# A change to a kernel

A Trainium2 kernel in raw Bass. Each change is traced through the code before it is run; then its result is given, and at the end why.

## The inputs

The reference program's inputs, by name, type and shape:

~~~text
x: float32 [4, 512, 128]
ctx_1024: float32 [4, 154, 128]
mask_BxS2_ff1: float32 [4, 154]
mask_Bx1xSxS2_ff0: float32 [4, 1, 512, 154]
L0_xattn_wq: float32 [128, 128]
L0_xattn_wk: float32 [128, 128]
L0_xattn_wv: float32 [128, 128]
L0_xattn_wo: float32 [128, 128]
L0_xattn_bo: float32 [128]
L0_xattn_ln_gamma: float32 [128]
L0_xattn_ln_beta: float32 [128]
L1_xattn_sa_wq: float32 [128, 128]
L1_xattn_sa_bq: float32 [128]
L1_xattn_sa_wk: float32 [128, 128]
L1_xattn_sa_bk: float32 [128]
L1_xattn_sa_wv: float32 [128, 128]
L1_xattn_sa_bv: float32 [128]
L1_xattn_sa_wo: float32 [128, 128]
L1_xattn_sa_bo: float32 [128]
L1_xattn_ca_wq: float32 [128, 128]
L1_xattn_ca_bq: float32 [128]
L1_xattn_ca_wk: float32 [128, 128]
L1_xattn_ca_bk: float32 [128]
L1_xattn_ca_wv: float32 [128, 128]
L1_xattn_ca_bv: float32 [128]
L1_xattn_ca_wo: float32 [128, 128]
L1_xattn_ca_bo: float32 [128]
L1_xattn_ln1_g: float32 [128]
L1_xattn_ln1_b: float32 [128]
L1_xattn_ln2_g: float32 [128]
L1_xattn_ln2_b: float32 [128]
L1_xattn_ln3_g: float32 [128]
L1_xattn_ln3_b: float32 [128]
L1_xattn_router_w: float32 [128, 8]
L1_xattn_router_b: float32 [8]
L1_xattn_e_w1: float32 [8, 128, 512]
L1_xattn_e_b1: float32 [8, 512]
L1_xattn_e_w2: float32 [8, 512, 128]
L1_xattn_e_b2: float32 [8, 128]
L2_xattn_ln1_g: float32 [128]
L2_xattn_ln1_b: float32 [128]
L2_xattn_ln2_g: float32 [128]
L2_xattn_ln2_b: float32 [128]
L2_xattn_ln3_g: float32 [128]
L2_xattn_ln3_b: float32 [128]
L2_xattn_a1_wq: float32 [128, 128]
L2_xattn_a1_wk: float32 [128, 128]
L2_xattn_a1_wv: float32 [128, 128]
L2_xattn_a1_wo: float32 [128, 128]
L2_xattn_a1_bo: float32 [128]
L2_xattn_a2_wq: float32 [128, 128]
L2_xattn_a2_wk: float32 [128, 128]
L2_xattn_a2_wv: float32 [128, 128]
L2_xattn_a2_wo: float32 [128, 128]
L2_xattn_a2_bo: float32 [128]
L2_xattn_ff_w1: float32 [128, 1024]
L2_xattn_ff_b1: float32 [1024]
L2_xattn_ff_w2: float32 [512, 128]
L2_xattn_ff_b2: float32 [128]
L2_xattn_d_q1: float32 [1]
L2_xattn_d_k1: float32 [1]
L2_xattn_d_v1: float32 [1]
L2_xattn_d_w1: float32 [1]
L2_xattn_d_q2: float32 [1]
L2_xattn_d_k2: float32 [1]
L2_xattn_d_v2: float32 [1]
L2_xattn_d_w2: float32 [1]
L3_xattn_ln1_w: float32 [128]
L3_xattn_ln2_w: float32 [128]
L3_xattn_Wq: float32 [128, 1024]
L3_xattn_Wk: float32 [128, 256]
L3_xattn_Wv: float32 [128, 256]
L3_xattn_Wo: float32 [1024, 128]
L3_xattn_Wgate: float32 [128, 512]
L3_xattn_Wup: float32 [128, 512]
L3_xattn_Wdown: float32 [512, 128]
~~~

## The kernel

This version passes the check below. Parts that the changes do not touch are left out, as marked.

~~~python
import concourse.bass as bass
import numpy as np
from concourse import mybir
from contextlib import ExitStack
B, TOKENS, CTX, D = 4, 512, 154, 128
P = 128
HEADS, HD = 16, 8
TILES = TOKENS // P
CTX_TAIL = CTX - P
GQ_HEADS, KV_HEADS, GQ_HD = 16, 4, 64
EXPERTS, FF = 8, 512
CH = FF // P
ROUND = 1.5 * 2.0 ** 23
HALF_ROUND = 1024.0
LOWEST = -1.0e30
STEPS = HEADS * 2
COLS = ["L1_xattn_sa_bq", "L1_xattn_sa_bk", "L1_xattn_ca_bq", "L1_xattn_ca_bk",
        "L0_xattn_ln_gamma", "L0_xattn_ln_beta", "L1_xattn_ln1_g", "L1_xattn_ln1_b", "L1_xattn_ln2_g",
        "L1_xattn_ln2_b", "L2_xattn_ln1_g", "L2_xattn_ln1_b", "L2_xattn_ln2_g", "L2_xattn_ln2_b",
        "L2_xattn_ln3_g", "L2_xattn_ln3_b", "L3_xattn_ln1_w", "L3_xattn_ln2_w"]
ROWS = ["L1_xattn_sa_bv", "L1_xattn_ca_bv", "L0_xattn_bo", "L1_xattn_sa_bo", "L1_xattn_ca_bo", "L2_xattn_a1_bo", "L2_xattn_a2_bo", "L2_xattn_ff_b2",
        "L0_xattn_ln_gamma", "L0_xattn_ln_beta", "L1_xattn_ln1_g", "L1_xattn_ln1_b", "L1_xattn_ln2_g",
        "L1_xattn_ln2_b", "L1_xattn_ln3_g", "L1_xattn_ln3_b"]
STEPS_SIZES = ["L2_xattn_d_q1", "L2_xattn_d_k1", "L2_xattn_d_v1", "L2_xattn_d_w1",
               "L2_xattn_d_q2", "L2_xattn_d_k2", "L2_xattn_d_v2", "L2_xattn_d_w2"]
class Attention:
    def __init__(self, index, name, cross, bias=False, masked=False, quant=0, causal=False, grouped=False):
        self.index, self.name, self.cross, self.bias, self.masked = index, name, cross, bias, masked
        self.quant, self.causal, self.grouped = quant, causal, grouped
        self.base = index * STEPS
        self.hT = (1, 2, 3, 5, 6, 8)[index]
        self.quant_base = (index - 3) * STEPS
        self.exact = index < 3
        self.lag = 3 if quant else 2
        if self.exact:
            self.steps = [(p, h) for h in range(HEADS) for p in range(2)]
        else:
            self.steps = [(p, h) for p in range(2) for h in range(HEADS)]
    def keys(self, p):
        return CTX if self.cross else (2 * P * (p + 1) if self.causal else TOKENS)
    def key_tiles(self, p):
        n = self.keys(p)
        return [(k, min(P, n - k * P)) for k in range((n + P - 1) // P)]
    def chunks(self, p):
        t, per = self.key_tiles(p), (4 if self.quant else 2)
        return [t[i:i + per] for i in range(0, len(t), per)]
    def units(self):
        out = []
        for g in range(GROUPS):
            if self.cross:
                out.append((g, None, [(1, 0, 0)]))
                out += [(g, h, [(0, 0, 0)]) for h in range(4 * g, 4 * g + 4)]
            else:
                for h in range(4 * g, 4 * g + 4):
                    out += [(g, h, [(0, 0, 0)]), (g, h, [(1, P, 0), (3, 3 * P, 3 * P)]), (g, h, [(2, 2 * P, 0)])]
        return out
GROUPS = HEADS // 4
Q_TERMS = [0, 0, 1, 0, 2, 1, 1, 2]
K_TERMS = [0, 1, 0, 2, 0, 1, 2, 1]
STACK = len(Q_TERMS) * HD
ATTNS = [Attention(0, "L0", cross=True, masked=True),
         Attention(1, "L1 self", cross=False, bias=True, causal=True),
         Attention(2, "L1 cross", cross=True, bias=True),
         Attention(3, "L2 self", cross=False, quant=1),
         Attention(4, "L2 cross", cross=True, quant=2),
         Attention(5, "L3", cross=True, masked=True, grouped=True)]
UNITS = {a.index: a.units() for a in ATTNS[:3]}
UNIT_BASE = {0: 0, 1: len(UNITS[0]), 2: len(UNITS[0]) + len(UNITS[1])}
ACT_STACKS = HEADS - 2
def columns(pieces):
    k, q, at = pieces[-1]
    return at + TOKENS - q
def count_chunks():
    number, copied, n, by = {}, [], 0, {"act": 0, "dve": 0}
    for a in ATTNS[3:]:
        for i, (p, _) in enumerate(a.steps):
            number[a.index, i] = list(range(n, n + len(a.chunks(p))))
            for _ in a.chunks(p):
                who = "act" if n % 2 and not a.quant else "dve"
                by[who] += 1
                copied.append((who, by[who]))
                n += 1
    return number, copied
CHUNK, COPIED = count_chunks()
POST_NORMS = ["L0_xattn_ln_gamma", "L1_xattn_ln1_g", "L1_xattn_ln2_g", "L1_xattn_ln3_g"]
POST_BIAS = ["L0_xattn_ln_beta", "L1_xattn_ln1_b", "L1_xattn_ln2_b", "L1_xattn_ln3_b"]
HT_SCALE = {2: "L0_xattn_ln_gamma", 3: "L1_xattn_ln1_g", 4: "L1_xattn_ln2_g", 5: "L2_xattn_ln1_g",
            6: "L2_xattn_ln2_g", 7: "L2_xattn_ln3_g", 8: "L3_xattn_ln1_w", 9: "L3_xattn_ln2_w"}
HT_BIAS = {2: "L0_xattn_ln_beta", 3: "L1_xattn_ln1_b", 4: "L1_xattn_ln2_b", 5: "L2_xattn_ln1_b",
           6: "L2_xattn_ln2_b", 7: "L2_xattn_ln3_b"}
SUM_BIAS = {1: "L0_xattn_bo", 2: "L1_xattn_sa_bo", 3: "L1_xattn_ca_bo", 5: "L2_xattn_a1_bo", 6: "L2_xattn_a2_bo",
            7: "L2_xattn_ff_b2"}
def build(nc, io, out):
    fp32, bf16, fp16, u32 = mybir.dt.float32, mybir.dt.bfloat16, mybir.dt.float16, mybir.dt.uint32
    ALU, ACT, AX = mybir.AluOpType, mybir.ActivationFunctionType, mybir.AxisListType
    ctx = ExitStack()
    with ctx:
        def sb(name, shape, dt=fp32):
            return ctx.enter_context(nc.sbuf_tensor(name, shape, dt))
        def sem(name):
            return ctx.enter_context(nc.semaphore(name))
        ident = sb("ident", [P, P])
        ident_half = sb("ident_half", [P, P], fp16)
        ident_bf = sb("ident_bf", [P, P], bf16)
        causalT = sb("causalT", [P, P], bf16)
        causal = sb("causal", [P, 2 * P], bf16)
# ... lines 107 to 154 left out
        mask_add = sb("mask_add", [P, TILES, CTX])
        k4_codes = sb("k4_codes", [P, 4, TOKENS], bf16)
        gq_qT = sb("gq_qT", [P, GQ_HEADS // 2, TOKENS])
        gq_o = sb("gq_o", [P, TILES, GQ_HEADS * GQ_HD])
# ... lines 159 to 171 left out
        top_rows = gq_v[:, :, :].rearrange("p a b -> p (a b)").bitcast(bf16).rearrange("p (a q) -> p a q", a=2)
        ones = sb("ones", [P, 4, P], bf16)
        ones_tail = sb("ones_tail", [P, 4, 32], bf16)
        v_wide = sb("v_wide", [P, TILES, 2, HEADS // 2 * (P + HD)])
# ... lines 176 to 189 left out
        turn = place.rearrange("p (a q) -> p a q", a=2)
        pT = k4_codes[:, :, :].rearrange("p a b -> p (a b)").bitcast(fp32).rearrange("p (a b q) -> p a b q", a=2, b=2)
        place = gq_o[:, 2:4, :].rearrange("p a b -> p (a b)").bitcast(bf16)
        pT_codes = place[:, 0:4 * TOKENS].rearrange("p (a b q) -> p a b q", a=2, b=TILES)
# ... lines 194 to 215 left out
        score = [ctx.enter_context(nc.psum_tensor(f"score{i}", [P, 2, 512], fp32)) for i in range(2)]
        trans = [ctx.enter_context(nc.psum_tensor(f"trans{i}", [P, 512], fp32)) for i in range(2)]
        acc = ctx.enter_context(nc.psum_tensor("acc", [P, 512], fp32))
        misc = ctx.enter_context(nc.psum_tensor("misc", [P, 512], fp32))
# ... lines 220 to 222 left out
        def one_bank(i, j):
            return score[i % 2][:, 0, j * CTX:(j + 1) * CTX]
# ... lines 225 to 308 left out
        def whole(t):
            return t[tuple(slice(None) for _ in t.shape)]
        def col(name):
            n = COLS.index(name)
            return cols[:, n:n + 1]
        def row_all(name):
            return rows[:, ROWS.index(name):ROWS.index(name) + 1, :].to_broadcast([P, TILES, D])
# ... lines 316 to 318 left out
        SEQUENCE_LOADS = 10
        def load_sequence(sp, one, arrived):
            col_dram = io["mask_BxS2_ff1"][one, :].rearrange("a k -> k a")
            for dst, src in [(x[:, :, :], x_dram[one, :, :, :].rearrange("a p t d -> p (a t) d")),
                             (ctx_in[:, 0, :], io["ctx_1024"][one, 0:P, :].rearrange("a p d -> p (a d)")),
                             (ctx_in[0:CTX_TAIL, 1, :], io["ctx_1024"][one, P:CTX, :].rearrange("a p d -> p (a d)")),
                             (pad_rep[:, :],
                              io["mask_BxS2_ff1"][one, :].rearrange("a k -> (a k)").partition_broadcast(P)),
                             (mask_add[:, :, :], mask_dram[one, :, :, :].rearrange("a p t k -> p (a t) k")),
                             (pad_col[:, 0:1], col_dram[0:P, :])] +\
                            [(pad_col[32 * j:32 * j + CTX_TAIL, 1:2], col_dram[P:CTX, :]) for j in range(4)]:
                sp.dma_start(dst, src).then_inc(arrived, 16)
        with nc.Block() as once:
# ... lines 332 to 337 left out
            for a, pre in enumerate(["L0_xattn_", "L1_xattn_sa_", "L1_xattn_ca_", "L2_xattn_a1_", "L2_xattn_a2_"]):
                for n, w in enumerate(["wq", "wk", "wv", "wo"]):
                    loads.append((attn_w[a][:, n, :], io[pre + w]))
            late_loads = [(e_b2, io["L1_xattn_e_b2"]), (e_w1, io["L1_xattn_e_w1"].rearrange("e d f -> d e f")),
                          (e_w2, io["L1_xattn_e_w2"].rearrange("e (c p) d -> p e c d", p=P)),
                          (ff_w1, io["L2_xattn_ff_w1"]),
                          (ff_w2, io["L2_xattn_ff_w2"].rearrange("(c p) d -> p c d", p=P)),
                          (gq_wv, io["L3_xattn_Wv"]), (gq_wo, io["L3_xattn_Wo"].rearrange("(c p) d -> p c d", p=P)),
                          (w_gate, io["L3_xattn_Wgate"]), (w_up, io["L3_xattn_Wup"]),
                          (w_down, io["L3_xattn_Wdown"].rearrange("(c p) d -> p c d", p=P))]
            late_weights = 16 * len(late_loads)
            @once.scalar
            def _(act):
                act.wait_ge(weights_in, 16 * len(loads))
                for dst, src in late_loads:
                    act.dma_start(whole(dst), src).then_inc(late_weights_in, 16)
            @once.sync
            def _(sp):
                for dst, src in loads:
                    sp.dma_start(dst if isinstance(dst, bass.AP) else whole(dst), src).then_inc(weights_in, 16)
                sp.wait_ge(ctx_in_cleared, 1)
                load_sequence(sp, bass.ds(0, 1), first_in)
                sp.wait_ge(first_in, SEQUENCE_LOADS * 16)
            @once.gpsimd
            def _(pool):
                nc.gpsimd.memset(ones[:, :, :], 0.0)
                nc.gpsimd.memset(ctx_in[:, :, :], 0.0)
                nc.gpsimd.memset(k4_codes[:, :, :], 0.0)
                nc.gpsimd.memset(pad_col[:, :], 1.0).then_inc(ctx_in_cleared, 1)
                nc.gpsimd.memset(gq_kT[:, :, :, :], 0.0)
                nc.gpsimd.memset(k_stack_ctx[:, :, :], 0.0)
                nc.gpsimd.memset(ctxT_tail4[:, :, :], 0.0)
                nc.gpsimd.memset(top_cols[:, :, :, :, :], 0.0)
                nc.gpsimd.memset(v_wide[:, :, :, :], 0.0).then_inc(cleared, 1)
                nc.gpsimd.memset(v_tail[:, :, :], 0.0).then_inc(cleared, 1)
                nc.gpsimd.memset(ones_tail[:, :, :], 0.0).then_inc(cleared, 1)
                pool.wait_ge(cleared, 3)
                wide = v_wide[:, :, :, :].rearrange("p t g (h c) -> p (t g) h c", c=P + HD)
                nc.gpsimd.memset(wide[:, :, :, P // 2:P // 2 + HD], 1.0)
            @once.vector
            def _(dve):
                for side, terms in (("q", Q_TERMS), ("k", K_TERMS)):
                    ins = nc.vector.memset(select[side][:, :, :], 0.0)
                ins.then_inc(select_cleared, 1)
                dve.wait_ge(weights_in, 16 * len(loads))
                dve.wait_ge(select_cleared, 1)
                dve.wait_ge(cleared, 3)
                for j in range(4):
                    nc.vector.memset(ones[32 * j:32 * j + 3, j, :], 1.0)
                    nc.vector.memset(ones_tail[32 * j:32 * j + 3, j, 0:CTX_TAIL], 1.0)
                for h in range(HEADS):
                    rows_h = slice(32 * (h % 4), 32 * (h % 4) + CTX_TAIL)
                    at = P // 2 + HD * (h % (HEADS // 2))
                    nc.vector.memset(v_tail[rows_h, h // 4, at:at + HD], 1.0)
                which = logits[:, :, :].rearrange("p a b -> p (a b)")
                nc.vector.tensor_reduce(which, ident[:, :].rearrange("p (c w) -> p w c", w=32), axis=AX.X, op=ALU.add)\
                    .then_inc(select_cleared, 1)
                dve.wait_ge(select_cleared, 2)
                for side, terms in (("q", Q_TERMS), ("k", K_TERMS)):
                    for n, part in enumerate(terms):
                        for two in range(2):
                            r = slice(32 * part, 32 * part + 32)
                            dst = select[side][r, two, :].rearrange("p (s n d) -> p s n d", s=2, d=HD)[:, :, n, :]
                            nc.vector.tensor_copy(
                                dst, which[r, 16 * two:16 * two + 16].rearrange("p (s d) -> p s d", d=HD))
                nc.vector.tensor_copy(ident_half[:, :], ident[:, :])
                nc.vector.tensor_copy(ident_bf[:, :], ident[:, :])
                nc.vector.tensor_copy(causal[:, :], causal_f[:, :])
                nc.vector.tensor_copy(causalT[:, :], causalT_f[:, :])
                nc.vector.memset(minus_half[:, :], -0.5).then_inc(out_written, 16)
                nc.vector.reciprocal(inv_sizes[:, :], sizes[:, :])
                for n, name in enumerate(["L1_xattn_sa_bq", "L1_xattn_ca_bq"]):
                    nc.vector.tensor_scalar(q_bias[:, n:n + 1], col(name), float(HD) ** -0.5, None, ALU.mult)
                for n in range(2):
                    q, k, vv, w = (sizes[:, 4 * n + i:4 * n + i + 1] for i in range(4))
                    nc.vector.tensor_scalar(exp_scale[:, n:n + 1], q, k, float(HD) ** -0.5, ALU.mult, ALU.mult)
                    nc.vector.tensor_scalar(out_scale[:, n:n + 1], vv, w, None, ALU.mult)
                half = GQ_HD // 2
                wq3 = gq_wq[:, :].rearrange("p (h d) -> p h d", d=GQ_HD)
                wqr = gq_wq_rot[:, :].rearrange("p (h d) -> p h d", d=GQ_HD)
                nc.vector.tensor_scalar(wqr[:, :, 0:half], wq3[:, :, half:], -1.0, None, ALU.mult)
                nc.vector.tensor_copy(wqr[:, :, half:], wq3[:, :, 0:half])
                wk3 = gq_wk_raw[:, :].rearrange("p (h d) -> p h d", d=GQ_HD)
                for twin in range(2):
                    nc.vector.tensor_copy(gq_wk[:, :, twin, :], wk3)
                    nc.vector.tensor_scalar(gq_wk_rot[:, :, twin, 0:half], wk3[:, :, half:], -1.0, None, ALU.mult)
                    nc.vector.tensor_copy(gq_wk_rot[:, :, twin, half:], wk3[:, :, 0:half])
        def copy_chunk(copy, s, c, tiles):
            full = [k for k, m in tiles if m == P]
            if full:
                ins = copy(pT[:, s % 2, full[0]:full[-1] + 1, :],
                           trans[c % 2][:, 0:2 * P * len(full)].rearrange("p (k q) -> p k q", q=2 * P))
            if len(full) < len(tiles):
                at = 2 * P * len(full)
                ins = copy(pT[0:CTX_TAIL, s % 2, tiles[-1][0], :], trans[c % 2][0:CTX_TAIL, at:at + 2 * P])
            return ins
        with nc.Fori(0, B) as b:
          with nc.Block() as block:
            @block.sync
            def _(sp):
                for a in ATTNS[:3]:
                    for n, side in enumerate("kq"):
                        sp.wait_ge(parts_ready, 2 * a.index + n + 1)
                        m = CTX if side == "k" and a.cross else TOKENS
                        for g in range(2, GROUPS):
                            for part in range(3):
                                sp.dma_start(fours[side][32 * part:32 * part + 32, g, 0:m],
                                             parts[side][32 * g:32 * g + 32, part, 0:m]).then_inc(four_moved[g], 16)
                sp.wait_ge(normed_ready, 9)
                sp.wait_ge(resid_ready, 8)
                load_sequence(sp, bass.ds((b + 1) % B, 1), next_in)
                sp.wait_ge(summed, 5)
                sp.dma_start(out_dram[bass.ds(b, 1), :, :, :].rearrange("a p t d -> p (a t) d"), y[:, :, :])\
                    .then_inc(out_written, 16)
                sp.wait_ge(next_in, SEQUENCE_LOADS * 16)
            @block.tensor
            def _(pe):
                def raise_tiles(src):
                    for t in range(TILES):
                        ins = nc.tensor.transpose(misc[:, t * P:(t + 1) * P], src[:, t, :], ident[:, :])
                    return ins
                def keep_clock(n):
                    for _ in range(n):
                        nc.tensor.matmul(trans[1][:, :], ident_bf[:, :], k4_codes[:, 0, :], start=True, stop=True)
                def raise_context(src, bank):
                    nc.tensor.transpose(bank[:, 0:P], src[:, 0, :], ident[:, :])
                    return nc.tensor.transpose(bank[:, P:CTX], src[0:CTX_TAIL, 1, :], ident[0:CTX_TAIL, 0:CTX_TAIL])
                def raise_normed(n):
                    pe.wait_ge(normed_ready, n)
                    raise_tiles(normed).then_inc(normedT_raised, 1)
                def project(a):
                    w = attn_w[a.index]
                    kv, n = (ctxT, CTX) if a.cross else (hT, TOKENS)
                    pe.wait_ge(hT_ready, a.hT)
                    def queries():
                        nc.tensor.matmul(misc[:, :], w[:, 0, :], hT[:, :], start=True, stop=True).then_inc(q_raised, 1)
                    if a.quant:
                        queries()
                    nc.tensor.matmul((trans[0] if a.exact else acc)[:, 0:n], w[:, 1, :], kv[:, 0:n], start=True, stop=True)\
                        .then_inc(k_raised, 1)
                    if a.exact:
                        queries()
                    if a.exact and a.cross:
                        nc.tensor.matmul(acc[:, 0:D], kv[:, 0:P], w[:, 2, :], start=True, stop=True)
                        ins = nc.tensor.matmul(acc[:, D:2 * D], ctxT_tail4[:, :, :].rearrange("p a k -> p (a k)"),
                                               w[:, 2, :], start=True, stop=True)
                    else:
                        bank = acc if a.exact else score[1][:, 1, :]
                        for k, m in a.key_tiles(1):
                            ins = nc.tensor.matmul(bank[0:m, k * D:(k + 1) * D], kv[:, k * P:k * P + m], w[:, 2, :],
                                                   start=True, stop=True)
                    ins.then_inc(v_raised, 1)
                    if a.exact:
                        keep_clock(0)
                def stack(a, n):
                    side, c, m = "kq"[n % 2], n // 2, CTX if n % 2 == 0 and a.cross else TOKENS
                    if n in (0, 4):
                        pe.wait_ge(four_ready, 2 * a.index + n // 4 + 1)
                    if n in (8, 12):
                        pe.wait_ge(four_moved[n // 4], 6 * 16 * (a.index + 1))
                    if n >= 6:
                        pe.wait_ge(stacked["act"], ACT_STACKS * a.index + n - 3)
                    bank = up_bank[n] if n < 4 else trans[n % 2]
                    nc.tensor.matmul(bank[:, 0:m], select[side][0:96, c % 2, :], fours[side][0:96, c // 2, 0:m],
                                     start=True, stop=True).then_inc(select_raised, 1)
                def scores(a, i):
                    p, h = a.steps[i]
                    n = a.keys(p)
                    if a.exact and i == 0:
                        pe.wait_ge(stacked["dve"], 2 * (a.index + 1))
                    if a.exact and i % 8 == 0:
                        pe.wait_ge(stacked["act"], ACT_STACKS * a.index + 2 + i // 2)
                    if i >= 2:
                        pe.wait_ge(top_ready if a.masked or a.exact else probs_ready, (a.base if a.masked or a.exact else a.quant_base) + i - 1)
                    for j in range(2):
                        t = 2 * p + j
                        dst = one_bank(i, j) if a.grouped else score[i % 2][:, j, 0:n]
                        if a.grouped:
                            q, k = gq_qT[:, h // 2, :], gq_kT[:, h % 2, h // (GQ_HEADS // KV_HEADS), :]
                        elif a.exact:
                            r = STACK * (h % 2)
                            q, k = q_stack[r:r + STACK, h // 2, :], (k_stack_ctx if a.cross else k_stack)[r:r + STACK, h // 2, :]
                        else:
                            r = 32 * (h // 4)
                            q, k = qT_codes[r:r + 32, :], k4_codes[r:r + 32, h % 4, :]
                        ins = nc.tensor.matmul(dst, q[:, t * P:(t + 1) * P], k[:, 0:n], start=True, stop=not a.causal)
                        if a.causal:
                            hidden = 2 * P if j == 0 else P
                            ins = nc.tensor.matmul(score[i % 2][:, j, n - hidden:n], ident_bf[:, :],
                                                   causal[:, 0:hidden], start=False, stop=True)
                    ins.then_inc(scores_ready, 1)
                def raise_tops(a, g):
                    pe.wait_ge(top_split, GROUPS * a.index + g + 1)
                    if g:
                        pe.wait_ge(top_rows_ready, GROUPS * a.index + g)
                    for t in range(TILES):
                        ins = nc.tensor.transpose(misc[:, :].bitcast(bf16)[:, t * P:(t + 1) * P],
                                                  top_cols[:, g % 2, t, :, :].rearrange("p j c -> p (j c)"),
                                                  ident_bf[:, :])
                    ins.then_inc(top_raised, 1)
                def scores_transposed(a, u):
# ... lines 539 to 544 left out
                    if u == 0 or UNITS[a.index][u - 1][0] != g:
                        pe.wait_ge(top_rows_ready, GROUPS * a.index + g + 1)
                    bank = trans[u % 2]
                    for k, q0, c0 in pieces:
                        n = TOKENS - q0
                        for j in (range(4) if head is None else [head % 4]):
# ... lines 551 to 555 left out
                            else:
                                dst = bank[:, c0:c0 + n]
                                keys = (k_stack_ctx if a.cross else k_stack)[r:r + STACK, h // 2, k * P:(k + 1) * P]
                                one = ones[:, j, :]
                            nc.tensor.matmul(dst, keys, q_stack[r:r + STACK, h // 2, q0:TOKENS], start=True, stop=False)
                            if a.causal:
                                nc.tensor.matmul(bank[:, c0:c0 + P], ident_bf[:, :], causalT[:, :],
                                                 start=False, stop=False)
                            ins = nc.tensor.matmul(dst, one, top_rows[:, g % 2, q0:TOKENS],
                                                   start=False, stop=True)
                    ins.then_inc(scoresT_ready, 1)
                def weigh_transposed(a, u):
# ... lines 568 to 608 left out
                def transposes(a, i):
# ... lines 610 to 614 left out
                    for c, tiles in zip(CHUNK[a.index, i], a.chunks(p)):
# ... lines 616 to 618 left out
                        for slot, (k, m) in enumerate(tiles):
                            for j in range(2):
                                at = slice((2 * slot + j) * P, (2 * slot + j + 1) * P)
                                if a.quant:
                                    ins = nc.tensor.transpose(trans[c % 2][:, :].bitcast(fp16)[0:m, at],
                                                              codes[:, i % 2, j, k * P:k * P + m], ident_half[:, :])
                                else:
                                    ins = nc.tensor.transpose(trans[c % 2][0:m, at],
                                                              probs[:, i % 2, j, k * P:k * P + m], ident[:, :])
                        ins.then_inc(chunk_raised, 1)
# ... lines 629 to 648 left out
                def grouped_out(s):
                    k = s // 2
                    pe.wait_ge(o_step_ready, s + 1)
                    if k:
                        pe.wait_ge(oT_ready, 2 + k)
                    p, c = k // 8, k % 8
                    for j in range(2):
                        ins = nc.tensor.transpose(out_bank[:, j * P:(j + 1) * P],
                                                  gq_o[:, 2 * p + j, c * P:(c + 1) * P], ident[:, :])
                    ins.then_inc(oT_raised, 1)
                    if k:
                        grouped_wo(k - 1)
                def grouped_wo(k):
                    p, c = k // 8, k % 8
                    pe.wait_ge(oT_ready, 2 + k + 1)
                    for j in range(2):
                        ins = nc.tensor.matmul(wo_bank[:, (2 * p + j) * D:(2 * p + j + 1) * D],
                                               gq_oT[:, c, (2 * p + j) * P:(2 * p + j + 1) * P], gq_wo[:, c, :],
                                               start=(k == 0 and j == 0), stop=(k == GQ_HEADS - 1 and j == 1))
                    if k == GQ_HEADS - 1:
                        ins.then_inc(wo_ready, 1)
                def attend(a):
                    if a.grouped:
                        pe.wait_ge(gq_q_ready, GQ_HEADS // 2)
                    else:
                        pe.wait_ge(q_ready, a.index - 2)
                    pe.wait_ge(k_ready, a.index - 2)
                    pe.wait_ge(v_ready, a.index - 2)
                    for i in range(STEPS + a.lag + (4 if a.grouped else 1)):
                        if i < STEPS:
                            scores(a, i)
                        if 0 <= i - a.lag < STEPS:
                            transposes(a, i - a.lag)
                        if a.lag < i <= STEPS + a.lag:
                            weigh(a, i - a.lag - 1)
                        if a.grouped and i >= a.lag + 4 and (i - a.lag) % 2:
                            grouped_out(i - a.lag - 4)
                def project_out(a):
                    if a.exact:
                        keep_clock(0)
                    else:
                        pe.wait_ge(o_ready, a.index - 2)
                        raise_tiles(o).then_inc(oT_raised, 1)
                        pe.wait_ge(oT_ready, a.index - 2)
                    for t in range(TILES):
                        if a.exact:
                            pe.wait_ge(halves_ready, 5 * a.index + 2 + t)
                        ins = nc.tensor.matmul(acc_t[:, t, :], oT[:, t * P:(t + 1) * P], attn_w[a.index][:, 3, :],
                                               start=True, stop=True)
                    ins.then_inc(wo_ready, 1)
                    keep_clock(0)
                def ups(w, c, bank):
                    return nc.tensor.matmul(bank, w[:, c * P:(c + 1) * P], hT[:, :], start=True, stop=True)
                def downs(bank, h, w):
                    for t in range(TILES):
                        for c in range(CH):
                            ins = nc.tensor.matmul(bank[:, t * D:(t + 1) * D], h[:, c, t * P:(t + 1) * P], w[:, c, :],
                                                   start=(c == 0), stop=(c == CH - 1))
                    return ins
                def experts():
                    pe.wait_ge(late_weights_in, late_weights)
                    pe.wait_ge(hT_ready, 4)
                    for t in range(TILES):
                        ins = nc.tensor.matmul(misc[:, t * EXPERTS:(t + 1) * EXPERTS], hT[:, t * P:(t + 1) * P],
                                               router_w[:, :], start=True, stop=True)
                    ins.then_inc(logits_raised, 1)
                    def up(e):
                        for c in range(CH):
                            n = e * CH + c
                            if n >= 4:
                                pe.wait_ge(up_done, n - 3)
                            ups(e_w1[:, e, :], c, up_bank[n % 4]).then_inc(up_raised, 1)
                    def down(e):
                        pe.wait_ge(up_done, (e + 1) * CH)
                        if e >= 2:
                            pe.wait_ge(down_added, e - 1)
                        downs(trans[e % 2], ff_h[:, e % 2, :, :], e_w2[:, e, :, :]).then_inc(down_raised, 1)
                    up(0)
                    for e in range(EXPERTS):
# ... lines 728 to 735 left out
                        if e == 3:
                            pe.wait_ge(combineT_ready, 1)
                            for t in range(TILES):
                                ins = nc.tensor.matmul(acc_t[:, t, :], combineT[:, t * P:(t + 1) * P], e_b2[:, :],
                                                       start=True, stop=True)
                            ins.then_inc(b2_raised, 1)
                        if e == 5:
# ... lines 743 to 745 left out
                def feed_forward(n, w_g, w_u, w_d):
                    for c in range(CH):
                        if c >= 2:
                            pe.wait_ge(gate_ready, n * CH + c - 1)
                        ups(w_g, c, score[0][:, c % 2, :]).then_inc(gate_raised, 1)
                        if c >= 2:
                            pe.wait_ge(ff_h_ready, n * CH + c - 1)
                        ups(w_u, c, score[1][:, c % 2, :]).then_inc(ff_up_raised, 1)
                    pe.wait_ge(ff_h_ready, (n + 1) * CH)
                    downs(trans[0], ff_h[:, 0, :, :], w_d).then_inc(ff_down_raised, 1)
                def grouped_project():
                    pe.wait_ge(hT_ready, 8)
                    pe.wait_ge(ctx_nT_ready, 1)
                    for g in range(KV_HEADS):
                        at = slice((g % 2) * CTX, (g % 2 + 1) * CTX)
                        wk = gq_wk[:, g, :, :].rearrange("p a d -> p (a d)")
                        wr = gq_wk_rot[:, g, :, :].rearrange("p a d -> p (a d)")
                        nc.tensor.matmul((acc if g // 2 else misc)[:, at], wk, ctx_nT[:, :], start=True, stop=True)
                        ins = nc.tensor.matmul(trans[g // 2][:, at], wr, ctx_nT[:, :], start=True, stop=True)
                    ins.then_inc(k_raised, 1)
                    for k, m in ((0, P), (1, CTX_TAIL)):
                        ins = nc.tensor.matmul(score[1][0:m, 1, k * KV_HEADS * GQ_HD:(k + 1) * KV_HEADS * GQ_HD],
                                               ctx_nT[:, k * P:k * P + m], gq_wv[:, :], start=True, stop=True)
                    ins.then_inc(v_raised, 1)
                    for c in range(GQ_HEADS // 2):
# ... lines 771 to 774 left out
                        at = slice(c * P, (c + 1) * P)
                        nc.tensor.matmul(score[0][:, c % 2, :], gq_wq[:, at], hT[:, :], start=True, stop=True)
                        nc.tensor.matmul(score[1][:, c % 2, :], gq_wq_rot[:, at], hT[:, :], start=True, stop=True)\
                            .then_inc(gq_q_raised, 1)
                raise_context(ctx_in, trans[0]).then_inc(ctxT_raised, 1)
                raise_tiles(x).then_inc(normedT_raised, 1)
                pe.wait_ge(ctxT_ready, 1)
# ... lines 782 to 803 left out
            def _(act):
                def features(n):
                    act.wait_ge(normedT_raised, n)
                    if n == 1:
                        ins = nc.scalar.copy(hT[:, :], misc[:, :])
                    elif n in HT_BIAS:
                        ins = nc.scalar.activation(hT[:, :], misc[:, :], ACT.Identity, bias=col(HT_BIAS[n]),
                                                   scale=col(HT_SCALE[n]))
                    else:
                        ins = nc.scalar.activation(hT[:, :], misc[:, :], ACT.Copy, scale=col(HT_SCALE[n]))
                    ins.then_inc(hT_ready, 1)
                def cast_queries(a):
                    act.wait_ge(q_raised, a.index + 1)
                    for dst in (qT, parts["q"][:, 0, :]):
                        if a.bias:
                            ins = nc.scalar.activation(dst, misc[:, :], ACT.Identity, scale=float(HD) ** -0.5,
                                                       bias=q_bias[:, a.index - 1:a.index])
                        else:
                            ins = nc.scalar.activation(dst, misc[:, :], ACT.Copy, scale=float(HD) ** -0.5)
                    ins.then_inc(q_cast, 1)
                def copy_stacks(a):
                    m = CTX if a.cross else TOKENS
                    for n in range(HEADS):
                        if n in (1, 3):
                            continue
                        act.wait_ge(select_raised, a.index * HEADS + n + 1)
                        bank = up_bank[n] if n < 4 else trans[n % 2]
                        if n % 2:
                            ins = nc.scalar.copy(q_stack[:, n // 2, :], bank[:, :])
                        else:
                            ins = nc.scalar.copy((k_stack_ctx if a.cross else k_stack)[:, n // 2, 0:m], bank[:, 0:m])
                        ins.then_inc(stacked["act"], 1)
                def attend_exact(a):
                    units = UNITS[a.index]
                    half = len(units) // 2
                    def copy_acc(n):
                        act.wait_ge(weighed, UNIT_BASE[a.index] + half * (n + 1))
                        if n:
                            act.wait_ge(halves_ready, 5 * a.index + 1)
                        nc.scalar.copy(acc_sb[:, :], acc[:, :]).then_inc(acc_copied, 1)
                    def copy_tops(g):
                        act.wait_ge(top_raised, GROUPS * a.index + g + 1)
                        nc.scalar.copy(top_rows[:, g % 2, :], misc[:, :].bitcast(bf16)[:, 0:TOKENS])\
                            .then_inc(top_rows_ready, 1)
                    copy_tops(0)
                    for u, (g, head, pieces) in enumerate(units):
# ... lines 850 to 855 left out
                        bias = pad_col_add[:, (head is None):(head is None) + 1] if a.index == 0 else 0.0
                        nc.scalar.activation(expT[:, u % 3, 0:n], trans[u % 2][:, 0:n], ACT.Exp, bias=bias)\
                            .then_inc(expT_ready, 1)
                        if g + 1 < GROUPS and u + 2 < len(units) and units[u + 2][0] != g and units[u + 1][0] == g:
# ... lines 860 to 915 left out
                def gates(n, func):
                    for c in range(CH):
                        act.wait_ge(gate_raised, n * CH + c + 1)
                        if c >= 2:
                            act.wait_ge(ff_h_ready, n * CH + c - 1)
                        bias = ffb_cols[:, CH + c:CH + c + 1] if n == 0 else 0.0
                        nc.scalar.activation(ff_g[:, c % 2, :], score[0][:, c % 2, :], func, bias=bias)\
                            .then_inc(gate_ready, 1)
                def outputs(a):
                    act.wait_ge(oT_raised, a.index - 2)
                    nc.scalar.copy(oT[:, :], misc[:, :]).then_inc(oT_ready, 1)
                act.wait_ge(ctxT_raised, 1)
                nc.scalar.copy(ctxT_tail4[:, :, 0:CTX_TAIL],
                               trans[0][:, P:CTX].unsqueeze(1).to_broadcast([P, 4, CTX_TAIL]))
                nc.scalar.copy(ctxT[:, :], trans[0][:, 0:CTX]).then_inc(ctxT_ready, 1)
                features(1)
                for a in ATTNS[:3]:
# ... lines 933 to 951 left out
            def _(dve):
                order = [0]
                def then(ins):
                    order[0] += 1
                    ins.then_inc(dve_order, 1)
                    dve.wait_ge(dve_order, order[0])
# ... lines 958 to 981 left out
                def spread_values(a, dst, src, at):
                    if a.bias:
                        r = slice(dst.start_partition(), dst.start_partition() + dst.shape[0])
                        bv = rows[r, ROWS.index(("L1_xattn_sa_bv", "L1_xattn_ca_bv")[a.index - 1]), at:at + src.free_size()]
                        if len(src.shape) == 3:
                            bv = bv.rearrange("p (h d) -> p h d", d=HD)
                        ins = nc.vector.tensor_tensor(dst, src, bv, ALU.add)
                    else:
                        ins = nc.vector.tensor_copy(dst, src)
                    ins.then_inc(v_spread, 1)
                def project(a):
                    n = CTX if a.cross else TOKENS
                    if a.quant:
                        dve.wait_ge(q_raised, a.index + 1)
                        s = 4 * (a.quant - 1)
                        def rounded(dst, src, size, m=P):
                            then(nc.vector.tensor_scalar(dst, src, inv_sizes[0:m, s + size:s + size + 1], ROUND,
                                                         ALU.mult, ALU.add))
                            then(nc.vector.tensor_scalar(dst, dst, ROUND - 128.0, ROUND + 127.0, ALU.max, ALU.min))
# ... lines 1001 to 1004 left out
                        for j in range(4):
                            ins = nc.vector.tensor_scalar(k4_codes[:, j, 0:n], kf[:, 0:n], -ROUND,
                                                          head_mask[:, j:j + 1], ALU.add, ALU.mult)
                        ins.then_inc(k_ready, 1)
# ... lines 1009 to 1015 left out
                    def split(side, n):
                        src, p3 = {"q": qT, "k": kf}[side], parts[side]
                        then(nc.vector.tensor_tensor(src[:, 0:n], src[:, 0:n], p3[:, 0, 0:n], ALU.subtract))
                        then(nc.vector.tensor_copy(p3[:, 1, 0:n], src[:, 0:n]))
                        nc.vector.tensor_tensor(p3[:, 2, 0:n], src[:, 0:n], p3[:, 1, 0:n], ALU.subtract)\
                            .then_inc(parts_ready, 1)
                    dve.wait_ge(k_raised, a.index + 1)
                    if a.index == 0:
                        nc.vector.tensor_scalar(pad_add[:, :], pad_rep[:, :], -1.0, 1.0e10, ALU.add, ALU.mult)
                        nc.vector.tensor_scalar(pad_col_add[:, :], pad_col[:, :], -1.0, 1.0e10, ALU.add, ALU.mult)
                        for dst in (kf[:, 0:n], parts["k"][:, 0, 0:n]):
                            ins = nc.vector.tensor_tensor(dst, trans[0][:, 0:n], pad_rep[:, :], ALU.mult)
                    else:
                        bias = col(("L1_xattn_sa_bk", "L1_xattn_ca_bk")[a.index - 1])
                        for dst in (kf[:, 0:n], parts["k"][:, 0, 0:n]):
                            ins = nc.vector.tensor_scalar(dst, trans[0][:, 0:n], bias, None, ALU.add)
                    then(ins)
                    split("k", n)
# ... lines 1034 to 1058 left out
                def split_tops(a, g):
                    tops = minus_top[:, :].rearrange("p (t h) -> p t h", h=HEADS)[:, :, 4 * g:4 * g + 4]
                    to = top_cols[:, g % 2, :, :, :]
                    dve.wait_ge(top_ready, a.base + 8 * (g + 1))
                    if g >= 2:
                        dve.wait_ge(top_raised, GROUPS * a.index + g - 1)
                    then(nc.vector.tensor_copy(to[:, :, :, 0], tops))
                    then(nc.vector.tensor_tensor(top_left[:, :, :], tops, to[:, :, :, 0], ALU.subtract))
                    then(nc.vector.tensor_copy(to[:, :, :, 1], top_left[:, :, :]))
                    nc.vector.tensor_tensor(to[:, :, :, 2], top_left[:, :, :], to[:, :, :, 1], ALU.subtract)\
                        .then_inc(top_split, 1)
                def divide_sums(a, n, piece, of):
                    at = slice(piece * TOKENS // of, (piece + 1) * TOKENS // of)
                    dve.wait_ge(acc_copied, 2 * a.index + n + 1)
                    then(nc.vector.reciprocal(inv_sum[:, at], acc_sb[P // 2:P, at]))
                    ins = nc.vector.tensor_tensor(oT[n * P // 2:(n + 1) * P // 2, at], acc_sb[0:P // 2, at],
                                                  inv_sum[:, at], ALU.mult)
                    if n or piece == of - 1:
                        ins.then_inc(halves_ready, 1)
                def attend_exact(a):
                    for g in range(GROUPS):
                        for i in range(8):
                            top(a, 8 * g + i)
                            if g == 3 and i % 2:
                                divide_sums(a, 0, i // 2, 4)
                        split_tops(a, g)
                        if g == 0:
                            values(a)
                    for t in range(TILES):
                        divide_sums(a, 1, t, TILES)
                def top(a, i):
# ... lines 1090 to 1107 left out
                    elif a.quant:
                        nc.vector.tensor_reduce(raw, score[i % 2][:, :, 0:n], axis=AX.X, op=ALU.max, negate=True)\
                            .then_inc(top_found, 1)
                        return
                    else:
                        ins = nc.vector.tensor_reduce(dst, score[i % 2][:, :, 0:n], axis=AX.X, op=ALU.max, negate=True)
                    ins.then_inc(top_ready, 1)
                def invert(a, i):
                    p, h = a.steps[i]
                    two = slice(2 * p, 2 * p + 2)
                    t, v_ = (z[:, :].rearrange("p (t h) -> p t h", h=HEADS)[:, two, h] for z in (total, inv_total))
                    dve.wait_ge(probs_ready, a.quant_base + i + 1)
                    if a.cross:
                        then(nc.vector.tensor_scalar(t, t, sizes[:, 7:8], None, ALU.mult))
                    nc.vector.reciprocal(v_, t).then_inc(inv_ready, 1)
                def grouped_step(a, i):
                    p, h = a.steps[i]
                    two = slice(2 * p, 2 * p + 2)
                    dve.wait_ge(pv_ready, a.quant_base + i + 1)
                    t, v_ = (z[:, :].rearrange("p (t h) -> p t h", h=HEADS)[:, two, h] for z in (total, inv_total))
                    then(nc.vector.reciprocal(v_, t))
                    bank = (misc if i % 2 else acc)[:, 0:2 * GQ_HD].rearrange("p (j d) -> p j d", j=2)
                    for j in range(2):
                        at = (2 * p + j) * HEADS + h
                        ins = nc.vector.tensor_scalar(gq_o[:, 2 * p + j, h * GQ_HD:(h + 1) * GQ_HD], bank[:, j, :],
                                                      inv_total[:, at:at + 1], None, ALU.mult)
                    ins.then_inc(o_step_ready, 1)
# ... lines 1135 to 1161 left out
                def copy_codes(s, c, tiles):
                    bank = trans[c % 2][:, :].bitcast(fp16)
                    full = [k for k, m in tiles if m == P]
                    ins = nc.vector.tensor_scalar(pT_codes[:, s % 2, full[0]:full[-1] + 1, :],
                                                  bank[:, 0:2 * P * len(full)].rearrange("p (k q) -> p k q", q=2 * P),
                                                  -HALF_ROUND, 255.0, ALU.add, ALU.min)
                    if len(full) < len(tiles):
                        at = 2 * P * len(full)
                        ins = nc.vector.tensor_scalar(pT_codes[0:CTX_TAIL, s % 2, tiles[-1][0], :],
                                                      bank[0:CTX_TAIL, at:at + 2 * P], -HALF_ROUND, 255.0,
                                                      ALU.add, ALU.min)
                    return ins
                def add_up(n, src):
                    dve.wait_ge(resid_ready, n)
                    if n == 1:
                        dve.wait_ge(out_written, (b + 1) * 16)
                    dst = x if 4 <= n <= 7 else y
                    return nc.vector.tensor_tensor(dst[:, :, :], src, resid[:, :, :], ALU.add)
                def sublayer(a):
                    project(a)
                    (attend_exact if a.exact else attend)(a)
                    dve.wait_ge(wo_ready, a.index + 1)
# ... lines 1184 to 1233 left out
                for e in range(EXPERTS):
# ... lines 1235 to 1237 left out
                    for t in range(TILES):
                        ins = nc.vector.scalar_tensor_tensor(
                            out=y[:, t, :], in0=trans[e % 2][:, t * D:(t + 1) * D], scalar=combine[:, t, e:e + 1],
                            in1=(y if e else x)[:, t, :], op0=ALU.mult, op1=ALU.add)
                    ins.then_inc(down_added, 1)
# ... lines 1243 to 1253 left out
                def feed_forward(n):
# ... lines 1255 to 1265 left out
                    dve.wait_ge(ff_down_raised, n + 1)
                down_t = trans[0][:, :].rearrange("p (t d) -> p t d", t=TILES)
                feed_forward(0)
                add_up(6, down_t).then_inc(summed, 1)
# ... lines 1270 to 1272 left out
                for g in range(KV_HEADS // 2):
                    two = [z[:, 0:2 * CTX].rearrange("p (g k) -> p g k", g=2)
                           for z in (acc if g else misc, trans[g])]
                    dst, tmp = turn[:, :, 0:CTX], turn[:, :, CTX:2 * CTX]
                    cs, sn = (rope_q[:, n:n + 1, 0:CTX].to_broadcast([P, 2, CTX]) for n in range(2))
# ... lines 1278 to 1301 left out
                add_up(8, down_t).then_inc(summed, 1)
            @block.gpsimd
            def _(pool):
                order = [0]
                def then(ins):
                    order[0] += 1
                    ins.then_inc(pool_order, 1)
                    pool.wait_ge(pool_order, order[0])
                def flat(z):
                    return z[:, :, :]
                def deviations(n):
                    pool.wait_ge(stats_ready, n)
                    nc.gpsimd.tensor_tensor(rstd[:, :], spread[:, :], minus_half[:, :], ALU.pow).then_inc(rstd_ready, 1)
                def post_norm(n):
                    pool.wait_ge(normed_ready, n)
                    then(nc.gpsimd.tensor_tensor(x[:, :, :], normed[:, :, :], row_all(POST_NORMS[n - 1]), ALU.mult))
                    nc.gpsimd.tensor_tensor(x[:, :, :], x[:, :, :], row_all(POST_BIAS[n - 1]), ALU.add)\
                        .then_inc(x_ready, 1)
                    pool.wait_ge(x_ready, n)
                def residual(bias):
                    if bias is None:
                        ins = nc.gpsimd.tensor_copy(resid[:, :, :], x[:, :, :])
                    else:
                        ins = nc.gpsimd.tensor_tensor(resid[:, :, :], x[:, :, :], row_all(bias), ALU.add)
                    ins.then_inc(resid_ready, 1)
                def quantise(a):
                    def heads(z, i):
                        p, h = a.steps[i]
                        return z[:, :].rearrange("p (t h) -> p t h", h=HEADS)[:, 2 * p:2 * p + 2, h]
                    def scale_top(i):
                        pool.wait_ge(top_found, a.quant_base + i + 1)
                        nc.gpsimd.tensor_scalar(heads(minus_top, i), heads(top_score, i),
                                                exp_scale[:, a.quant - 1:a.quant], None, ALU.mult).then_inc(top_ready, 1)
# ... lines 1335 to 1360 left out
                pool.wait_ge(ctx_stats, 1)
                nc.gpsimd.tensor_tensor(rstd[:, 0:2], spread[:, 0:2], minus_half[:, 0:2], ALU.pow).then_inc(ctx_rstd, 1)
                deviations(4)
                post_norm(4)
# ... lines 1365 to 1388 left out
            def _(sp):
                sp.wait_ge(out_written, 16 * (B + 1))
def constants():
# ... lines 1392 to 1397 left out
    c["expert_no"] = np.tile(np.arange(EXPERTS, dtype=np.float32), (P, 1))
    inv_freq = (np.float32(1.0) / np.float32(10000.0) ** (np.arange(0, GQ_HD, 2, dtype=np.float32) / np.float32(GQ_HD)))
    angle = (np.arange(TOKENS, dtype=np.float32)[:, None] * inv_freq[None, :].astype(np.float32)).astype(np.float64)
    angle = np.tile(angle, (1, P // (GQ_HD // 2))).T
# ... lines 1402 to 1404 left out
def kernel(**inputs):
# ... lines 1406 to 1417 left out
    io = {n: nc.dram_tensor("in_" + n, z.shape, mybir.dt.from_np(z.dtype), kind="ExternalInput").ap() for n, z in arrays.items()}
    out = nc.dram_tensor("out", (B, TOKENS, D), mybir.dt.float32, kind="ExternalOutput").ap()
# ... lines 1420 to 1422 left out
~~~

## The check

Each version is built for the chip and then run in the instruction-level simulator with its race detector on. The run must end, and the outputs must be finite and agree with the reference within bounds. A version can fail by a data race, a semaphore race, a deadlock, NaN or inf, wrong values, a read of memory that it has not written, or a refusal by the build. The simulator fills memory that was never written with NaN and refuses most reads of bytes that still belong to an earlier tile. The race detector takes semaphore waits and drains, with what follows from them, as order. Queue order serves between TensorE's matmuls and transposes, except in the row-tile case below; on another engine it does not order a compute instruction's write after an earlier compute instruction's read, whatever the distance. It also counts as data races, when nothing orders them, two engines on one PSUM bank and 32-partition quadrant, reads included; two matmuls from different row tiles of one tiling mode into one bank and quadrant; and two Pool instructions in which different Q7 cores both read or both write the same 16 partitions, the cores being counted from each operand's start partition. A wait on an engine's compute instruction covers its earlier compute instructions. Most reads of SBUF or PSUM bytes last written under another tensor's name are refused, padding included.

## Change 1, to the kernel above

~~~diff
--- before.py
+++ after.py
@@ -488,7 +488,7 @@
                                                    start=True, stop=True)
                     ins.then_inc(v_raised, 1)
                     if a.exact:
-                        keep_clock(0)
+                        keep_clock(8)
                 def stack(a, n):
                     side, c, m = "kq"[n % 2], n // 2, CTX if n % 2 == 0 and a.cross else TOKENS
                     if n in (0, 4):
@@ -685,7 +685,7 @@
                             grouped_out(i - a.lag - 4)
                 def project_out(a):
                     if a.exact:
-                        keep_clock(0)
+                        keep_clock(8)
                     else:
                         pe.wait_ge(o_ready, a.index - 2)
                         raise_tiles(o).then_inc(oT_raised, 1)
@@ -696,7 +696,7 @@
                         ins = nc.tensor.matmul(acc_t[:, t, :], oT[:, t * P:(t + 1) * P], attn_w[a.index][:, 3, :],
                                                start=True, stop=True)
                     ins.then_inc(wo_ready, 1)
-                    keep_clock(0)
+                    keep_clock(8)
                 def ups(w, c, bank):
                     return nc.tensor.matmul(bank, w[:, c * P:(c + 1) * P], hT[:, :], start=True, stop=True)
                 def downs(bank, h, w):
~~~

### Trace

1. The diff has three hunks, all in the PE stream.
 - `project`, exact branch: `keep_clock(0)` becomes `keep_clock(8)` after `v_raised`.
 - `project_out`, exact branch: the same change before the `halves_ready` waits.
 - `project_out`, all callers: the same change after `wo_ready`.
 Each call issues eight matmuls that write all of `trans[1]` and read `ident_bf` and `k4_codes[:, 0, :]`. No semaphore count changes, since `keep_clock` increments nothing.

2. Operand legality. `ident_bf` is [128,128] bf16 and the moving operand is [128,512] bf16. The output is 512 fp32, which is 2 KiB, exactly one bank. The Trainium skill's limit of one bank per matmul holds. `start=True` clears bits only in the bank of `trans[1]`; `acc`, `misc` and `trans[0]` are other tensors of one bank each. The open results there keep their values. Legal.

3. Hunk 1, bank ownership. In L0 `project`, keys go to `trans[0]`, queries to `misc` and values to `acc`. DVE reads `trans[0][:, 0:n]` for keys, and ACT reads `trans[0]` for the context. Neither touches `trans[1]`. Next comes `stack`: n=5 is the first printed use of `trans[1]` (`up_bank` for n<4 is left out), and PE write after PE write keeps queue order, full array both times. Closed by that order for the printed users.

4. Hunk 2, bank ownership. For L0 there are 4*5 = 20 units, so the last unit u=19 uses `trans[1]`, read by ACT's `Exp`, which then increments `expT_ready`. Could keep_clock overwrite it early? The wait in `weigh_transposed` is left out. Weighing consumes `expT`, which that same activation produces, so its wait must cover the bank read; the exact line is unseen. No fault is shown.

5. Hunk 3, bank ownership. For L2 self, DVE's `copy_codes` reads `trans[c % 2]`; PE reaches this point after `o_ready`, incremented late on DVE. After L1 cross the next user is `downs(trans[e % 2])`, on PE itself. After L2 cross, `feed_forward` uses `trans[0]`, and `grouped_project` writes `trans[1]` later on PE. Closed for the printed users.

6. Ordering on `k4_codes`. DVE rewrites it in the quantised `project`, which needs that attention's key result through `k_raised`. That PE increment follows the preceding `project_out` and its eight matmuls, and a wait on an engine's compute instruction covers its earlier compute instructions. In L3, `copy_chunk` writes `pT` after `chunk_raised`, which also follows on PE. No write races with the new reads on printed lines.

7. First trip, contents. `nc.gpsimd.memset(k4_codes[:, :, :], 0.0)` and the copy into `ident_bf` sit in the `once` block, which ends before the loop's block. At b=0 the L0 and L1 calls multiply zeros, and `trans[1]` becomes finite zeros. After L2 self and L2 cross, the codes are integers clamped to [-128, 127] times a head mask: finite as well.

8. Contents at b=1. Nothing printed clears `k4_codes` inside `nc.Fori(0, B)`. L3 is not quantised, so its `copy_chunk` fills `pT = k4_codes[...].bitcast(fp32)` shaped [128, 2, 2, 256]. One slot is 256 fp32, or 1024 bytes, exactly `k4_codes[:, 0, :]` (512 bf16). So `pT[:, 0, 0, :]`, tile 0 of every even step, lies under the new operand. At the end of b=0 it holds transposed fp32 exponentials of step 14 of the second pair.

9. Is that finite as bf16? It is the same tensor name and written, so no refusal. Each fp32 gives a high half that is the value and a low half of mantissa bits. A low half with bits 14..7 all ones is bf16 inf or NaN. With 128*256 = 32768 values and a 1 in 256 chance for ordinary mantissas, about 128 appear, fewer where masked keys give zero.

10. Effect. Hunk 1 at b=1, L0 multiplies the identity by this. A zero weight times inf or NaN is NaN, so one bad element spoils its whole column of `trans[1]`. Does it reach `out`? `stack` at n=5 writes with `start=True`, and in L0 covers all 512 columns. `scores_transposed` also begins with `start=True`. So the output itself stays clean; the NaN exists on the way, in a matmul's operand and result. The b=2 and b=3 trips repeat it.

11. Weighing. Races and counts close on printed lines. The riskiest new access is the bf16 read of `k4_codes[:, 0, :]` after L3 stored fp32 there. NaN in `trans[1]` at b=1 is nearly certain from the data, and a check that counts NaN on the way should stop there. A pass remains possible if only live values are examined. Forecast: NaN on the way.

Verdict before the run: it produces NaN or inf (chance of passing: 42 in 100).

### Result

The version produced NaN or inf.

~~~text
NonfiniteError: k4_codes has 126 nan elements, 0.1922607421875%
~~~

## Trying a fix

Steps 8 to 10 found this: the 126 nan elements, 0.1922607421875% of the 65536 in `k4_codes[:, 0, :]`, are fp32 `pT` words read as bf16. `keep_clock` needs a 512-column bf16 operand that stays finite; `ones` is filled in `once`, and no printed loop line rewrites it.

~~~diff
--- before.py
+++ after.py
@@ -459,5 +459,6 @@
                 def keep_clock(n):
                     for _ in range(n):
-                        nc.tensor.matmul(trans[1][:, :], ident_bf[:, :], k4_codes[:, 0, :], start=True, stop=True)
+                        nc.tensor.matmul(trans[1][:, :], ident_bf[:, :], ones[:, :, :].rearrange("p a k -> p (a k)"),
+                                         start=True, stop=True)
                 def raise_context(src, bank):
                     nc.tensor.transpose(bank[:, 0:P], src[:, 0, :], ident[:, :])
~~~

`ones` is [128, 4, 128] bf16 and holds only zeros and ones, so every product with `ident_bf` is finite on each trip. Both operands are complete before the loop, the output still fills one bank, and no count changes. The remaining risk is a race on `trans[1]`: the wait in `weigh_transposed` is left out. Weighing needs `expT`, so the bank read is likely covered, and a pass is expected. Chance of passing: 87 in 100.

The patched version passed the check.

The patched version passed in the simulator and was not run on a chip. The run confirms that `ones` is a finite operand for every call, and reports no race on `trans[1]`, which the forecast could only call likely from a left-out line. The patch cures the fault for the check and adds no wait. All three calls keep eight full-width matmuls; no hunk was run alone.

## Why change 1 failed

The rule that decides is the checker's: the message names the operand `k4_codes`, although by the printed lines its product in `trans[1]` is discarded. Before the change each printed `keep_clock(0)` issued nothing, so on the printed lines no matmul read `k4_codes[:, 0, :]` as bf16 between L3's fp32 stores and the next trip's quantised `project`, which writes codes there again before the `scores` of L2 read it.

On a chip, after the L0 and L1 calls, the printed next writers of `trans[1]` use `start=True`, and the Trainium skill's PSUM page says such a matmul overwrites the data.

On a chip. Only the checker objects to this; by the code and the pages no harm to the result on a chip follows (not run).

The trace in hindsight. The forecast was right, and for the right cause. Steps 8 and 9 decided it: the fp32 alias under the operand, then the count of low halves, close to the number reported. Step 10 put the NaN "in a matmul's operand and result"; the message names the operand. Step 11's doubt, whether only live values are examined, is settled: the dead product did not excuse its operand. Step 4 rested on the unprinted wait in `weigh_transposed`, and step 3 on the unprinted `up_bank`. Step 3's "full array both times" is inexact: `stack` contracts over partitions 0 to 95 only. The patched version keeps the same eight-matmul writes to `trans[1]` and passed, so the checker finds no race in them.

To carry over. When a change adds a read, even by a dummy matmul whose result is discarded, check what the operand's bytes hold on every loop trip, under each bitcast alias, and not only after the initial memset. An fp32 tile read as bf16 can yield NaN even if every fp32 value is finite.
